# Staging of the Wq chunks in the attention phase: ring slots, the split of the head sums over the second tile, and the wait before the next keys block

A Trainium2 kernel in raw Bass, reviewed for correctness before it was run.

## The reference

~~~python
import numpy as np
import jax
import jax.numpy as jnp
def _softmax(x, axis=-1):
    return jax.nn.softmax(x, axis=axis)
def _gelu(x):
    return jax.nn.gelu(x, approximate=True)
def _silu(x):
    return jax.nn.silu(x)
def _sigmoid(x):
    return jax.nn.sigmoid(x)
def _layernorm(x, axis=-1, eps=1e-05):
    m = jnp.mean(x, axis=axis, keepdims=True)
    v = jnp.var(x, axis=axis, keepdims=True)
    return (x - m) / jnp.sqrt(v + eps)
def _scatter_add(tgt, idx, src, axis=0):
    return tgt.at[idx].add(src)
def _segment_sum(src, seg, n):
    return jax.ops.segment_sum(src, seg, n)
kernel_name = 'mk_perceiver_d1_seqx_r2_d7e19f'
def setup_inputs(seed: int=0):
    np.random.seed(seed)
    _w = jnp.asarray
    def _rec_inputs():
        import jax
        import jax.numpy as jnp
        _rk = jax.random.key(seed)
        x = -7.109e-05 + 0.9999 * jax.random.normal(jax.random.fold_in(_rk, 1), (64, 32, 2048), jnp.float32)
        _lenS = 32 - jax.random.randint(jax.random.fold_in(_rk, 7), (64,), 0, max(1, 32 // 4) + 1, jnp.int32)
        _lenS2 = 257 - jax.random.randint(jax.random.fold_in(_rk, 8), (64,), 0, max(1, 257 // 4) + 1, jnp.int32)
        _ctx_4096P = jax.random.normal(jax.random.fold_in(_rk, 11), (64, 16, 2048), jnp.float32)
        _ctx_4096c = jax.random.dirichlet(jax.random.fold_in(_rk, 511), 0.3 * jnp.ones((16,), jnp.float32), (64, 257))
        _ctx_4096t = jnp.einsum('bsk,bkd->bsd', _ctx_4096c, _ctx_4096P)
        _ctx_4096t = _ctx_4096t * jax.lax.rsqrt(jnp.mean(jnp.square(_ctx_4096t)) + 1e-12) * 0.953939
        ctx_4096 = -0.00010331 + 0.999899 * (_ctx_4096t + 0.3 * jax.random.normal(jax.random.fold_in(_rk, 611), (64, 257, 2048), jnp.float32))
        return (x, ctx_4096)
    x, ctx_4096 = _rec_inputs()
    def _L0_xattn_setup():
        import jax, jax.numpy as jnp
        import numpy as np
        key = jax.random.key(seed)
        k1, k2 = jax.random.split(key)
        B, Lq, Lk, D = (16, 512, 1024, 2048)
        query = jax.random.normal(k1, (B, Lq, D), dtype=jnp.float32)
        key_t = jax.random.normal(k2, (B, Lk, D), dtype=jnp.float32)
        return {'query': query, 'key': key_t}
    _L0_xattn_all = _L0_xattn_setup()
    _L0_xattn_in = {k: v for k, v in _L0_xattn_all.items() if k in ()}
    del _L0_xattn_all
    def _L0_attn_setup():
        import jax, jax.numpy as jnp
        import numpy as np
        EMB_DIM = 2048
        N_HEADS = 32
        QKV_DIM = EMB_DIM // N_HEADS
        B, S = (4, 2048)
        key = jax.random.key(seed)
        ks = jax.random.split(key, 7)
        std = 1.0 / np.sqrt(EMB_DIM)
        x = jax.random.normal(ks[0], (B, S, EMB_DIM), dtype=jnp.float32)
        Wq = jax.random.normal(ks[1], (EMB_DIM, QKV_DIM, N_HEADS), dtype=jnp.float32) * std
        bq = jnp.zeros((QKV_DIM, N_HEADS), dtype=jnp.float32)
        Wk = jax.random.normal(ks[2], (EMB_DIM, QKV_DIM, 1), dtype=jnp.float32) * std
        bk = jnp.zeros((QKV_DIM, 1), dtype=jnp.float32)
        Wv = jax.random.normal(ks[3], (EMB_DIM, QKV_DIM, 1), dtype=jnp.float32) * std
        bv = jnp.zeros((QKV_DIM, 1), dtype=jnp.float32)
        return {'x': x, 'Wq': Wq, 'bq': bq, 'Wk': Wk, 'bk': bk, 'Wv': Wv, 'bv': bv}
    _L0_attn_all = _L0_attn_setup()
    _L0_attn_in = {k: v for k, v in _L0_attn_all.items() if k in ('Wq', 'bq', 'Wk', 'bk', 'Wv', 'bv')}
    del _L0_attn_all
    def _L0_ffn_setup():
        import jax, jax.numpy as jnp
        import numpy as np
        OUT, IN, GROUP = (2048, 2048, 32)
        NGROUPS = OUT * IN // GROUP
        key = jax.random.key(seed)
        k1, k2, k3, k4 = jax.random.split(key, 4)
        x = jax.random.normal(k1, (4, 1024, IN), dtype=jnp.float32)
        weight_q3 = jax.random.randint(k2, (NGROUPS, GROUP), 0, 8, dtype=jnp.int32)
        ranges = jnp.sort(jax.random.normal(k3, (NGROUPS, 2), dtype=jnp.float32), axis=-1)
        weight_ranges = ranges.astype(jnp.float16)
        bias = jax.random.normal(k4, (OUT,), dtype=jnp.float16)
        return {'x': x, 'weight_q3': weight_q3, 'weight_ranges': weight_ranges, 'bias': bias}
    _L0_ffn_all = _L0_ffn_setup()
    _L0_ffn_in = {k: v for k, v in _L0_ffn_all.items() if k in ('weight_q3', 'weight_ranges', 'bias')}
    del _L0_ffn_all
    return {'x': x, 'ctx_4096': ctx_4096, 'L0_attn_Wq': _L0_attn_in['Wq'], 'L0_attn_bq': _L0_attn_in['bq'], 'L0_attn_Wk': _L0_attn_in['Wk'], 'L0_attn_bk': _L0_attn_in['bk'], 'L0_attn_Wv': _L0_attn_in['Wv'], 'L0_attn_bv': _L0_attn_in['bv'], 'L0_ffn_weight_q3': _L0_ffn_in['weight_q3'], 'L0_ffn_weight_ranges': _L0_ffn_in['weight_ranges'], 'L0_ffn_bias': _L0_ffn_in['bias']}
def reference(x, ctx_4096, L0_attn_Wq, L0_attn_bq, L0_attn_Wk, L0_attn_bk, L0_attn_Wv, L0_attn_bv, L0_ffn_weight_q3, L0_ffn_weight_ranges, L0_ffn_bias):
    import jax
    import jax.numpy as jnp
    def _L0_xattn_ref(query, key):
        import jax, jax.numpy as jnp
        import numpy as np
        a = jnp.einsum('bqd,bkd->bqk', query, key)
        e = jax.nn.softmax(a, axis=-1)
        c = jnp.einsum('bqk,bkd->bqd', e, key)
        return c
    def _L0_attn_ref(x, Wq, bq, Wk, bk, Wv, bv):
        import jax, jax.numpy as jnp
        import numpy as np
        EMB_DIM = 2048
        N_HEADS = 32
        QKV_DIM = EMB_DIM // N_HEADS
        B, S = (4, 2048)
        q = jnp.einsum('bsD,Ddh->bsdh', x, Wq) + bq
        k = (jnp.einsum('bsD,Ddh->bsdh', x, Wk) + bk)[..., 0]
        v = (jnp.einsum('bsD,Ddh->bsdh', x, Wv) + bv)[..., 0]
        qkv_dim = q.shape[-2]
        n_heads = q.shape[-1]
        scale = 1.0 / jnp.sqrt(jnp.asarray(qkv_dim, dtype=q.dtype))
        scores = jnp.einsum('bsdh,bse->bsde', q, k) * scale
        p = jax.nn.softmax(scores, axis=-1)
        o = jnp.einsum('bsde,bse->bsd', p, v)
        out = jnp.broadcast_to(o[..., None], o.shape + (n_heads,))
        return out.reshape(x.shape[:-1] + (qkv_dim * n_heads,))
    def _L0_ffn_ref(x, weight_q3, weight_ranges, bias):
        import jax, jax.numpy as jnp
        import numpy as np
        OUT, IN, GROUP = (2048, 2048, 32)
        NGROUPS = OUT * IN // GROUP
        r = weight_ranges.astype(jnp.float32)
        x_min = r[:, 0:1]
        x_max = r[:, 1:2]
        w = weight_q3.astype(jnp.float32) / 7.0 * (x_max - x_min) + x_min
        w = w.reshape(OUT, IN)
        out = jnp.einsum('bsi,oi->bso', x, w) + bias.astype(jnp.float32)
        return out
    x = x + _L0_xattn_ref(_layernorm(x, axis=-1), ctx_4096)
    x = x + _L0_attn_ref(_layernorm(x, axis=-1), L0_attn_Wq, L0_attn_bq, L0_attn_Wk, L0_attn_bk, L0_attn_Wv, L0_attn_bv)
    x = x + _L0_ffn_ref(_layernorm(x, axis=-1), L0_ffn_weight_q3, L0_ffn_weight_ranges, L0_ffn_bias)
    return x
_drawn_inputs = setup_inputs
def setup_inputs(seed=0):
    import zlib
    import numpy as np
    out = dict(_drawn_inputs(seed))
    spreads = {'L0_attn_bq': (0.0, 0.1), 'L0_attn_bk': (0.0, 0.1), 'L0_attn_bv': (0.0, 0.1)}
    factors = {}
    for name, (base, spread) in spreads.items():
        noise = np.random.default_rng([zlib.crc32(name.encode()), seed]).standard_normal(out[name].shape)
        drawn = base * np.exp(spread * noise) if base else spread * noise
        out[name] = jnp.asarray(drawn.astype(out[name].dtype))
    for name, factor in factors.items():
        out[name] = (out[name] * factor).astype(out[name].dtype)
    return out
~~~

## The kernel before

This version passed the check below.

Parts that the change does not touch are left out, as marked.

~~~python
from contextlib import ExitStack
import concourse.bass as bass
from concourse import mybir
F32 = mybir.dt.float32
F16 = mybir.dt.float16
BF16 = mybir.dt.bfloat16
I32 = mybir.dt.int32
NS = 4
LEVELS = 7.0
ALU = mybir.AluOpType
ACT = mybir.ActivationFunctionType
AX = mybir.AxisListType
P = 128
EPS = 1e-5
LO = 2048.0
class Shared:
    def __init__(self, xa, x2, last, row_slots, xb, w_low_last, prod, w_high_last, keysT, w_high_2, xn1T, step_of, least_of, rng,
                 qkv, top, den, num, rden, o, q_rows, ranges, rng_loaded, rows_loaded, range_step, ranges_ready,
                 scaled, w_ready):
        self.xa, self.x2 = xa, x2
        self.last, self.row_slots = last, row_slots
        self.xb, self.w_low_last = xb, w_low_last
# ... lines 23 to 29 left out
        self.scaled, self.w_ready = scaled, w_ready
def wait(eng, sem, value):
    if isinstance(value, int) and value <= 0:
        return
# ... lines 34 to 36 left out
def at(eng, value):
    return value if isinstance(value, int) else eng.snap(value)
def late(i, turns):
    return not isinstance(i, int) or i >= turns
# ... lines 41 to 47 left out
def build(nc, x, ctx_kv, Wq, bq, Wk, bk, Wv, bv, q3, ranges, bias, out):
    B, Q, D = x.shape
    K = ctx_kv.shape[1]
    DH, H = Wq.shape[1], Wq.shape[2]
    NB = P // Q
    NT = B // NB
    DC = D // P
    KC = K // P
    DB = D // 512
    CPB = 512 // P
    NW = 3 * DH
    GROUP = q3.shape[1]
    G = D // GROUP
# ... lines 61 to 63 left out
    x2_dram = nc.dram_tensor("x2_scratch", (B * Q, D), F32).ap()
    with ExitStack() as ctx:
        def sb(name, shape, dt):
            return ctx.enter_context(nc.sbuf_tensor(name, shape, dt))
        def sem(name):
            return ctx.enter_context(nc.semaphore(name))
# ... lines 70 to 72 left out
        OT = D // P
# ... lines 74 to 76 left out
        prod = sb("prod", [P, 2 * D], F32)
        xn1T = sb("xn1T", [P, DC, P], F32)
        keysT = sb("keysT", [P, 2 * D], F32)
        steps = xn1T[:].rearrange("p c n -> p (c n)")
        shared = Shared(
# ... lines 82 to 105 left out
            w_ready=sem("w_ready"))
        attention(nc, ident, consts, consts_ready, x_tok, ctx_kv, Wq, bq, Wk, bk, Wv, bv, x2_dram, shared,
                  NT, NB, Q, D, DC, KC, DB, CPB, DH, H, NW, GROUP, G)
        feed_forward(nc, ident, consts, x2_dram, bias, out_tok, shared, NT, D, DC, DB, CPB, DH, H, GROUP, G)
EARLY_ROWS = 8
def row_slot(t):
    return t % 4 if t < EARLY_ROWS else t % 2
def rows_landed(t):
    return 16 * (t // 4 + 1 if t < EARLY_ROWS else (t - EARLY_ROWS) // 2 + EARLY_ROWS // 4 + 1)
def scale_rows(nc, dve, w, t, GROUP, G):
    rows = w.row_slots[row_slot(t)]
    dve.wait_ge(w.rows_loaded[row_slot(t)], rows_landed(t))
    nc.vector.tensor_tensor(rows.rearrange("p (g r) -> p g r", r=GROUP),
                            rows.bitcast(I32).rearrange("p (g r) -> p g r", r=GROUP),
                            w.step_of[:, t, :].unsqueeze(2).broadcast_to((P, G, GROUP)),
                            ALU.mult).then_inc(w.scaled, 1)
def add_least(nc, pool, w, t, GROUP, G):
    pool.wait_ge(w.scaled, t + 1)
    rows = w.row_slots[row_slot(t)].rearrange("p (g r) -> p g r", r=GROUP)
    nc.gpsimd.tensor_tensor(rows, rows, w.least_of[:, t, :].unsqueeze(2).broadcast_to((P, G, GROUP)),
                            ALU.add).then_inc(w.w_ready, 1)
def norm_factors(nc, pool, link, stats, factors, consts):
    v, y, a, r, nb = (factors[:, n:n + 1] for n in range(5))
    minus_half, eps, three_halves, minus_one = (consts[:, n:n + 1] for n in range(4))
    link(nc.gpsimd.tensor_tensor(v, stats[:, 1:2], eps, ALU.add))
    link(nc.gpsimd.tensor_tensor(y, v, minus_half, ALU.pow))
    link(nc.gpsimd.tensor_tensor(a, y, y, ALU.mult))
    link(nc.gpsimd.tensor_tensor(a, a, v, ALU.mult))
    link(nc.gpsimd.tensor_tensor(a, a, minus_half, ALU.mult))
    link(nc.gpsimd.tensor_tensor(a, a, three_halves, ALU.add))
    link(nc.gpsimd.tensor_tensor(r, y, a, ALU.mult))
    link(nc.gpsimd.tensor_tensor(a, stats[:, 0:1], r, ALU.mult))
    return nc.gpsimd.tensor_tensor(nb, a, minus_one, ALU.mult)
NORM_LINKS = 8
NORM_CONSTS = (-0.5, EPS, 1.5, -1.0)
CONSTS_READY = 6
def attention(nc, ident, consts, consts_ready, x_tok, ctx_kv, Wq, bq, Wk, bk, Wv, bv, x2_dram, shared,
              NT, NB, Q, D, DC, KC, DB, CPB, DH, H, NW, GROUP, G):
    SCALE = float(DH) ** -0.5
    DS = DH // NS
    K0 = KC * P
    WRING, W_LAST = 4, 12
    XN2_PAIR = 4
    PROJECT_AT = 8
    PV_ORDER = tuple(range(1, DB)) + (0,)
    EXP_AFTER = (1, 3, 5, 7)
    W_EARLY, W_HALF, W_MORE = 2, 4, 6
    with ExitStack() as ctx:
        def sb(name, shape, dt=F32):
            return ctx.enter_context(nc.sbuf_tensor(name, shape, dt))
        def psum(name, shape):
            return ctx.enter_context(nc.psum_tensor(name, shape, F32))
        def sem(name):
            return ctx.enter_context(nc.semaphore(name))
        xa, xb, xn1T, last, prod = shared.xa, shared.xb, shared.xn1T, shared.last, shared.prod
        qkv, top, den, num, rden, o = shared.qkv, shared.top, shared.den, shared.num, shared.rden, shared.o
        keys = sb("keys", [P, DB + 1, NB, KC, 512])
        xn = sb("xn", [P, D])
        xn2T = sb("xn2T", [P, DC, P])
        keysT = shared.keysT.rearrange("p (r b k) -> p r b k", b=NB, k=K0)
        wqkv = sb("wqkv", [P, DC, NW])
        bias_qkv = sb("bias_qkv", [P, NW])
        wstage = ([prod[:, 2 * h:2 * h + 2].rearrange("p s q k -> p (s q k)") for h in range(2)]
                  + [keys[:, 0, 2 * h:2 * h + 2].rearrange("p b c n -> p (b c n)") for h in range(2)])
        junk = sb("junk", [P, D], BF16)
        probs = sb("probs", [P, K0])
        probsT = sb("probsT", [P, KC, P])
        bn1 = sb("bn1", [P, DB, 6])
        bn2 = sb("bn2", [P, DB, 6])
        mv1 = sb("mv1", [P, 2])
        mv2 = sb("mv2", [P, 2])
        nf1 = sb("nf1", [P, 5])
        nf2 = sb("nf2", [P, 5])
        s_last = sb("s_last", [P, 2])
        row = sb("row", [P, 8])
        kext = sb("kext", [P, 2])
        qlow = sb("qlow", [P, DH])
        bank = [psum(f"bank{n}", [P, 512]) for n in range(4)]
        scores = psum("scores", [P, 512])
        pvb = [psum(f"pv{n}", [P, 512]) for n in range(2)]
        qkv_sums = psum("qkv_sums", [P, 512])
        x_loaded = [sem(f"x_loaded{n}") for n in range(2)]
        last_loaded = [sem(f"last_loaded{n}") for n in range(2)]
        keys_loaded = [sem(f"keys_loaded{n}") for n in range(DB + 1)]
        w_loaded = [sem(f"w_loaded{n}") for n in range(WRING)]
        small_loaded = sem("small_loaded")
        wkv_loaded = sem("wkv_loaded")
        w_summed = sem("w_summed")
        bank_full = [sem(f"bank_full{n}") for n in range(4)]
        bank_emptied = [sem(f"bank_emptied{n}") for n in range(4)]
# ... lines 196 to 199 left out
        probsT_read = sem("probsT_read")
        pv_filled = sem("pv_filled")
        pv_emptied = sem("pv_emptied")
        stats1_ready = sem("stats1_ready")
        stats2_ready = sem("stats2_ready")
        factors1_ready = sem("factors1_ready")
        factors2_ready = sem("factors2_ready")
        xn1_ready = sem("xn1_ready")
        xn2_ready = sem("xn2_ready")
        last_scored = sem("last_scored")
        negmax_ready = sem("negmax_ready")
        probs_ready = sem("probs_ready")
        residual_ready = sem("residual_ready")
        top_ready = sem("top_ready")
        prod_ready = sem("prod_ready")
        exp_ready = sem("exp_ready")
        den_ready = sem("den_ready")
        weighted_ready = sem("weighted_ready")
        num_ready = sem("num_ready")
        o_ready = sem("o_ready")
        x2_ready = sem("x2_ready")
        x2_stored = [sem(f"x2_stored{n}") for n in range(2)]
        softmax_step = sem("softmax_step")
        dve_passed = sem("dve_passed")
        sp_passed = sem("sp_passed")
        top_step = sem("top_step")
        ext_step = sem("ext_step")
        bn1_step = sem("bn1_step")
        bn2_step = sem("bn2_step")
        rden_step = sem("rden_step")
        bias_step = sem("bias_step")
        outer_step = sem("outer_step")
        norm1_step = sem("norm1_step")
        norm2_step = sem("norm2_step")
        def w_slot(c):
            return c % WRING if c < W_LAST else c % 2
        def w_landed(c):
            return 16 * (c // WRING + 1 if c < W_LAST else W_LAST // WRING + (c - W_LAST) // 2 + 1)
        def xn1_use(i):
            return 1 if isinstance(i, int) and i == 0 else i * 10
        def pair_use(i, j):
            if isinstance(i, int) and i == 0:
                return j + 2
            return i * 10 + (j + 1 if j < XN2_PAIR else j + 2)
        def xn2_use(i):
            return i * 10 + (XN2_PAIR + 1) if not isinstance(i, int) or i < NT else i * 10
        def tiles(eng, tile):
            tile(0, 0)
            tile(1, 1)
            with eng.Fori(1, NT // 2 - 1) as j:
                tile(j * 2, 0)
                tile(j * 2 + 1, 1)
            tile(NT - 2, 0)
            tile(NT - 1, 1)
        def landed(i, p):
            return i * 8 + (16 - 8 * p)
        def slot(d, p):
            return DB if d == 0 and p == 1 else d
        def keys_landed(i, p, d):
            return landed(i, p) * NB if d == 0 else (i + 1) * (16 * NB)
        block = ctx.enter_context(nc.Block())
        @block.sync
        def _(sp):
            def load_x(i, p, freed=0):
                row0 = at(sp, i * P)
                wait(sp, residual_ready, freed)
                sp.dma_start(xa[:, p, :], x_tok[bass.ds(row0, P), :]).then_inc(x_loaded[p], 16)
            def load_last(i, p):
                batch = [at(sp, i * NB + b) for b in range(NB)]
                wait(sp, residual_ready, i - 1)
                for b in range(NB):
                    sp.dma_start(last[b * Q:(b + 1) * Q, p, :],
# ... lines 272 to 276 left out
                                 ctx_kv[bass.ds(batch[b], 1), 0:K0, d * 512:(d + 1) * 512]
                                 .rearrange("a (c p) n -> p (a c) n", p=P)
                                 ).then_inc(keys_loaded[slot(d, p)], 16)
            def load_first(i, p):
                batch = [at(sp, i * NB + b) for b in range(NB)]
                wait(sp, pv_filled, i * DB - DB)
                pass_by(sp, sp_passed)
                load_block(i, p, 0, batch)
            def load_others(i, p):
                batch = [at(sp, i * NB + b) for b in range(NB)]
                for n, d in enumerate(PV_ORDER[:-1]):
                    wait(sp, pv_filled, i * DB + (n + 1 - DB))
                    pass_by(sp, sp_passed)
                    load_block(i, p, d, batch)
            def store_x2(m, p):
                row0 = at(sp, m * P)
                wait(sp, x2_ready, m + 1)
                sp.dma_start(x2_dram[bass.ds(row0, P), :], xb[:, p, :]).then_inc(x2_stored[p], 16)
            load_x(0, 0)
            load_first(0, 0)
            load_others(0, 0)
            load_last(0, 0)
            load_x(1, 1)
            load_last(1, 1)
            load_first(1, 1)
            def tile(i, p):
                if late(i, 2):
                    store_x2(i - 2, p)
                if not isinstance(i, int) or i + 1 < NT:
                    load_others(i + 1, 1 - p)
                if not isinstance(i, int) or i + 2 < NT:
                    load_x(i + 2, p, freed=i + 1)
                    load_last(i + 2, p)
                    if isinstance(i, int) and i == 0:
                        sp.wait_ge(w_summed, W_LAST)
                    load_first(i + 2, p)
            tiles(sp, tile)
            sp.wait_ge(residual_ready, NT - 1)
            sp.dma_start(shared.rng, shared.ranges).then_inc(shared.rng_loaded, 16)
            sp.dma_start(last[:, 0, :].bitcast(I32), shared.q_rows[0]).then_inc(shared.rows_loaded[0], 16)
            sp.wait_ge(residual_ready, NT)
            sp.dma_start(last[:, 1, :].bitcast(I32), shared.q_rows[1]).then_inc(shared.rows_loaded[1], 16)
            sp.wait_ge(chunk_scored, NT * DC)
            for t in (2, 3):
                sp.dma_start(shared.row_slots[t].bitcast(I32), shared.q_rows[t]).then_inc(shared.rows_loaded[t], 16)
            for p in range(2):
                sp.wait_ge(x2_stored[p], 16 * (NT // 2 - 1))
        @block.tensor
        def _(pe):
            def turn(n, s, blocks):
                wait(pe, bank_emptied[s], n - 1)
                for j, block_in in enumerate(blocks):
                    mm = nc.tensor.transpose(bank[s][:, j * P:(j + 1) * P], block_in, ident[:])
                mm.then_inc(bank_full[s], 1)
            def turn_tokens(n, source):
                for u in range(4):
                    turn(n, u, [source[:, (4 * u + j) * P:(4 * u + j + 1) * P] for j in range(4)])
            def turn_chunk(i, p, c):
                block_slot = slot(c // CPB, p)
                if c % CPB == 0:
                    pe.wait_ge(keys_loaded[block_slot], keys_landed(i, p, c // CPB))
                for h in range(2):
                    turn(pair_use(i, c // 2), 2 * (c % 2) + h,
                         [keys[:, block_slot, 2 * h + b, kc, (c % CPB) * P:(c % CPB + 1) * P]
                          for b in range(2) for kc in range(KC)])
            def score_chunk(i, c):
                if c == 0:
                    wait(pe, probsT_read, i)
                if c % 4 == 0:
                    pe.wait_ge(bank_emptied[c // 4], xn1_use(i))
                for h in range(2):
                    pe.wait_ge(bank_emptied[2 * (c % 2) + h], pair_use(i, c // 2))
                for b in range(NB):
                    mm = nc.tensor.matmul(scores[b * Q:(b + 1) * Q, 0:K0], xn1T[:, c, b * Q:(b + 1) * Q],
                                          keysT[:, c % 4, b, :], start=(c == 0), stop=(c == DC - 1))
                mm.then_inc(chunk_scored, 1)
            def project(i):
                wait(pe, qkv_read, i - 1)
                for u in range(4):
                    pe.wait_ge(bank_emptied[u], xn2_use(i))
                for c in range(DC):
                    mm = nc.tensor.matmul(qkv_sums[:, 0:NW], xn2T[:, c, :], wqkv[:, c, :],
                                          start=(c == 0), stop=(c == DC - 1))
                mm.then_inc(qkv_done, 1)
            def turn_xn1(i):
# ... lines 362 to 367 left out
            def tile(i, p):
                for c in range(DC):
                    if c + 2 < DC:
                        turn_chunk(i, p, c + 2)
                    if c + 2 == 2 * XN2_PAIR - 1 and late(i, 1):
# ... lines 373 to 388 left out
                for n, d in enumerate(PV_ORDER):
                    wait(pe, pv_emptied, i * DB + (n - 1))
                    for kc in range(KC):
                        for b in range(NB):
# ... lines 393 to 397 left out
                if second:
                    pe.wait_ge(w_summed, DC)
                    pe.wait_ge(wkv_loaded, 32)
                    project(1)
# ... lines 402 to 410 left out
        def _(act):
# ... lines 412 to 420 left out
            def empty_chunk(i, c):
                wait(act, chunk_scored, i * DC + (c - 3))
                for h in range(2):
                    empty(pair_use(i, c // 2), 2 * (c % 2) + h,
                          keysT[:, c % 4, 2 * h:2 * h + 2, :].rearrange("p b k -> p (b k)"))
            def tile(i, p):
                for c in range(DC):
                    if c >= 2:
                        empty_chunk(i, c)
# ... lines 430 to 433 left out
                act.wait_ge(negmax_ready, i + 1)
                wait(act, probsT_done, i)
                nc.scalar.activation(probs[:], scores[:, 0:K0], ACT.Exp, bias=row[:, 1:2],
                                     accum_out=row[:, 2:3]).then_inc(probs_ready, 1)
# ... lines 438 to 453 left out
        def _(dve):
            def stats1(i, p):
                dve.wait_ge(x_loaded[p], landed(i, p))
                wait(dve, factors1_ready, i)
                for d in range(DB):
                    nc.vector.bn_stats(bn1[:, d], xa[:, p, d * 512:(d + 1) * 512]).then_inc(bn1_step, 1)
                dve.wait_ge(bn1_step, (i + 1) * DB)
                pass_by(dve, dve_passed)
                nc.vector.bn_aggr(mv1[:], bn1[:].rearrange("p d s -> p (d s)")).then_inc(stats1_ready, 1)
            def normalise(i, factors_ready, xn_ready, target, source, factors):
                dve.wait_ge(factors_ready, i + 1)
                nc.vector.tensor_scalar(target, source, factors[:, 3:4], factors[:, 4:5], ALU.mult,
                                        ALU.add).then_inc(xn_ready, 1)
            def qkv_out(i, p):
                q, k = qkv[:, p, 0:DH], qkv[:, p, DH:2 * DH]
                dve.wait_ge(qkv_done, i)
                nc.vector.tensor_tensor(qkv[:, p], qkv_sums[:, 0:NW], bias_qkv[:], ALU.add).then_inc(qkv_read, 1)
                dve.wait_ge(qkv_read, i)
                nc.vector.tensor_reduce(kext[:, 0:1], k, AX.X, ALU.max).then_inc(ext_step, 1)
                nc.vector.tensor_reduce(kext[:, 1:2], k, AX.X, ALU.min).then_inc(ext_step, 1)
                dve.wait_ge(ext_step, i * 2)
                nc.vector.tensor_scalar(qlow[:], q, kext[:, 1:2], None, ALU.mult).then_inc(top_step, 1)
                dve.wait_ge(top_step, i)
                nc.vector.scalar_tensor_tensor(top[:, p], q, kext[:, 0:1], qlow[:],
                                               ALU.mult, ALU.max).then_inc(top_ready, 1)
            def sum_probs(m, s):
                dve.wait_ge(exp_ready, m * NS + (s + 1))
                nc.vector.tensor_reduce(den[:, s * DS:(s + 1) * DS], prod[:, s], AX.X,
                                        ALU.add).then_inc(den_ready, 1)
            def sum_weighted(m, s):
                dve.wait_ge(weighted_ready, m * NS + (s + 1))
                nc.vector.tensor_reduce(num[:, s * DS:(s + 1) * DS], prod[:, s], AX.X,
                                        ALU.add).then_inc(num_ready, 1)
            def finish_self(m):
                dve.wait_ge(den_ready, m * NS + NS)
                nc.vector.reciprocal(rden[:], den[:]).then_inc(rden_step, 1)
                dve.wait_ge(rden_step, m + 1)
                dve.wait_ge(num_ready, m * NS + NS)
                nc.vector.tensor_tensor(o[:], num[:], rden[:], ALU.mult).then_inc(o_ready, 1)
            def sum_heads(c):
                dve.wait_ge(w_loaded[w_slot(c)], w_landed(c))
                nc.vector.tensor_reduce(wqkv[:, c, 0:DH],
                                        wstage[w_slot(c)].rearrange("p (d h) -> p d h", h=H),
                                        AX.X, ALU.add).then_inc(w_summed, 1)
            def score_last(i, p):
                dve.wait_ge(last_loaded[p], i * (8 * NB) + (16 - 8 * p) * NB)
                dve.wait_ge(xn1_ready, i + 1)
                nc.vector.tensor_tensor_reduce(out=junk[:], in0=xn[:], in1=last[:, p, :], scale=1.0,
                                               scalar=0.0, op0=ALU.mult, op1=ALU.add,
                                               accum_out=s_last[:, p:p + 1]).then_inc(last_scored, 1)
            def tile(i, p):
                link = chain(dve, softmax_step, i * 4)
                more = not isinstance(i, int) or i + 1 < NT
                if isinstance(i, int) and i == 1:
                    for c in range(W_EARLY):
                        sum_heads(c)
                if late(i, 2):
                    sum_probs(i - 2, 0)
                    sum_probs(i - 2, 1)
                    sum_weighted(i - 2, 0)
                    sum_probs(i - 2, 2)
                    sum_weighted(i - 2, 1)
                    sum_probs(i - 2, 3)
                    sum_weighted(i - 2, 2)
                    sum_weighted(i - 2, 3)
                    finish_self(i - 2)
                if more:
                    stats1(i + 1, 1 - p)
                if late(i, 2):
                    qkv_out(i, 1 - p)
                if more:
                    dve.wait_ge(bank_full[3], xn2_use(i) if late(i, 1) else xn1_use(i))
                    dve.wait_ge(last_scored, i + 1)
                    normalise(i + 1, factors1_ready, xn1_ready, xn[:], xa[:, 1 - p, :], nf1)
                    if late(i, 1):
                        score_last(i + 1, 1 - p)
                if isinstance(i, int) and i == 1:
                    for c in range(W_EARLY, W_HALF):
                        sum_heads(c)
                dve.wait_ge(chunk_scored, (i + 1) * DC)
                wait(dve, probs_ready, i * 2)
                link(nc.vector.tensor_reduce(row[:, 0:1], scores[:, 0:K0], AX.X, ALU.max))
                dve.wait_ge(last_scored, i + 1)
# ... lines 537 to 546 left out
                if isinstance(i, int) and i == 1:
                    for c in range(W_HALF, W_MORE):
                        sum_heads(c)
                dve.wait_ge(residual_ready, i + 1)
                wait(dve, factors2_ready, i)
                for n, d in enumerate(PV_ORDER):
                    part = xb[:, p, d * 512:(d + 1) * 512]
# ... lines 554 to 561 left out
                if isinstance(i, int) and i == 1:
                    for c in range(W_MORE, DC):
                        sum_heads(c)
                if isinstance(i, int) and i == NT - 1:
# ... lines 566 to 575 left out
                if isinstance(i, int) and i == 0:
                    score_last(1, 1)
                dve.wait_ge(last_scored, i + 2 if more else NT)
                normalise(i, factors2_ready, xn2_ready, xn[:], xb[:, p, :], nf2)
                if isinstance(i, int) and i == 1:
# ... lines 581 to 596 left out
        def _(pool):
            def factors(i, step, mv, nf, stats_ready, factors_ready, xn_ready):
                link = chain(pool, step, i * NORM_LINKS)
                pool.wait_ge(stats_ready, i + 1)
                wait(pool, xn_ready, i)
                norm_factors(nc, pool, link, mv, nf, consts).then_inc(factors_ready, 1)
            def product(m, p, s):
                n = m * NS + (s + 1)
                S = prod[:, s]
# ... lines 606 to 611 left out
            def weigh(m, p, s):
                pool.wait_ge(den_ready, m * NS + (s + 1))
                S = prod[:, s]
                nc.gpsimd.tensor_tensor(S, S, qkv[:, p, 2 * DH:3 * DH].unsqueeze(1).broadcast_to((P, DS, DH)),
                                        ALU.mult).then_inc(weighted_ready, 1)
            def products(m, p, slices):
                pool.wait_ge(top_ready, m + 1)
                for s in slices:
                    product(m, p, s)
            def add_self(m, p):
                pool.wait_ge(o_ready, m + 1)
                rows = xb[:, p, :].rearrange("p (d h) -> p d h", h=H)
                nc.gpsimd.tensor_tensor(rows, rows,
                                        o[:].unsqueeze(2).broadcast_to((P, DH, H)),
                                        ALU.add).then_inc(x2_ready, 1)
            def tile(i, p):
                for s in range(NS):
                    weigh(i - 2, p, s)
                add_self(i - 2, p)
                if not isinstance(i, int) or i + 1 < NT:
                    factors(i + 1, norm1_step, mv1, nf1, stats1_ready, factors1_ready, xn1_ready)
                products(i - 1, 1 - p, range(NS))
                factors(i, norm2_step, mv2, nf2, stats2_ready, factors2_ready, xn2_ready)
            nc.gpsimd.memset(ident[:], 0.0).then_inc(consts_ready, 1)
            for n, value in enumerate(NORM_CONSTS):
                nc.gpsimd.memset(consts[:, n:n + 1], value).then_inc(consts_ready, 1)
            pool.wait_ge(consts_ready, CONSTS_READY - 1)
            nc.gpsimd.affine_select(out=ident[:], in_=ident[:], compare_op=ALU.not_equal, fill=1.0, base=0,
                                    pattern=[[-1, P]], channel_multiplier=1).then_inc(consts_ready, 1)
            pool.dma_start(xb[:, 0, :], bq.rearrange("d h -> (d h)").unsqueeze(0).broadcast_to((P, DH * H))
                           ).then_inc(small_loaded, 16)
            pool.dma_start(bias_qkv[:, DH:2 * DH], bk.rearrange("d o -> o d").broadcast_to((P, DH))
                           ).then_inc(small_loaded, 16)
            pool.dma_start(bias_qkv[:, 2 * DH:3 * DH], bv.rearrange("d o -> o d").broadcast_to((P, DH))
                           ).then_inc(small_loaded, 16)
            def load_w(c):
                wait(pool, w_summed, c - (WRING if c < W_LAST + 2 else 2) + 1)
                if c == 2:
                    pool.wait_ge(pv_filled, DB)
                pool.dma_start(wstage[w_slot(c)], Wq[c * P:(c + 1) * P].rearrange("p d h -> p (d h)")
                               ).then_inc(w_loaded[w_slot(c)], 16)
            factors(0, norm1_step, mv1, nf1, stats1_ready, factors1_ready, xn1_ready)
            factors(1, norm1_step, mv1, nf1, stats1_ready, factors1_ready, xn1_ready)
            pool.dma_start(wqkv[:, :, DH:2 * DH], Wk.rearrange("(c p) d o -> p c (d o)", p=P)
                           ).then_inc(wkv_loaded, 16)
            pool.dma_start(wqkv[:, :, 2 * DH:3 * DH], Wv.rearrange("(c p) d o -> p c (d o)", p=P)
                           ).then_inc(wkv_loaded, 16)
            for c in range(2):
                load_w(c)
            factors(0, norm2_step, mv2, nf2, stats2_ready, factors2_ready, xn2_ready)
            for c in range(2, W_HALF):
                load_w(c)
            factors(2, norm1_step, mv1, nf1, stats1_ready, factors1_ready, xn1_ready)
            for c in range(W_HALF, DC):
                load_w(c)
            factors(1, norm2_step, mv2, nf2, stats2_ready, factors2_ready, xn2_ready)
            products(0, 0, range(NS))
            with pool.Fori(1, NT // 2 - 1) as j:
                tile(j * 2, 0)
                tile(j * 2 + 1, 1)
            tile(NT - 2, 0)
            tile(NT - 1, 1)
            add_least(nc, pool, shared, 0, GROUP, G)
            for s in range(NS):
                weigh(NT - 2, 0, s)
def feed_forward(nc, ident, consts, x2_dram, bias, out_tok, shared, NT, D, DC, DB, CPB, DH, H, GROUP, G):
    SCALE = float(DH) ** -0.5
    DS = DH // NS
    SELF_ADDS = (5, 11)
    SELF_PRODUCTS = (5, 6, 7, 8)
    SELF_EXPS = (5, 6, 7, 8)
    SELF_SUMS = {5: (0,), 6: (1,), 7: (2,), 8: (3,), 10: (4, 5), 11: (6, 7)}
    SELF_WEIGHS = {9: (0, 1), 10: (2, 3)}
    SELF_FINISH = 11
    SELF_STORES = (7, 12)
    OT = D // P
    with ExitStack() as ctx:
        def sb(name, shape, dt=F32):
            return ctx.enter_context(nc.sbuf_tensor(name, shape, dt))
        def sem(name):
            return ctx.enter_context(nc.semaphore(name))
        w_high = [sb(f"w_high{d}", [P, DC, 512], F16)[:] for d in range(2)] + [shared.w_high_2, shared.w_high_last]
        w_low = [sb(f"w_low{d}", [P, DC, 512], F16)[:] for d in range(DB - 1)] + [shared.w_low_last]
        bias_row = sb("bias_row", [P, D], F16)
        xn3 = sb("xn3", [P, D])
        row_slots = shared.row_slots
        def x2(i, p):
            return shared.x2[:, p, :] if isinstance(i, int) and i < 2 else shared.last[:, p, :]
        xb, qkv, top, prod = shared.xb, shared.qkv, shared.top, shared.prod
        den, num, rden, o = shared.den, shared.num, shared.rden, shared.o
        x_high = sb("x_high", [P, 2, DC, P], F16)
        x_low = sb("x_low", [P, 2, DC, P], F16)
        x_small = sb("x_small", [P, 2, DC, P], F16)
        bn3 = sb("bn3", [P, DB, 6])
        mv3 = sb("mv3", [P, 2])
        nf3 = sb("nf3", [P, 5])
        bank = [ctx.enter_context(nc.psum_tensor(f"turned{n}", [P, 512], F32)) for n in range(4)]
        y = [ctx.enter_context(nc.psum_tensor(f"y{n}", [P, 512], F32)) for n in range(DB)]
# ... lines 710 to 738 left out
        TPB = CPB
# ... lines 740 to 749 left out
        def rows_use(t):
            return t + 1 if t < TPB else t + 3
        def rows_beside(d, p):
            t = TPB * (d + 1) + 2 * p
            if d == DB - 1:
                return (), ()
            if d == 0:
                return ((t - 1,), (t, t + 1)) if p == 1 else ((), (t,))
            return (t,), (t + 1,)
        def token_use(i):
            return TPB + 1 + i if isinstance(i, int) and i < 2 else i + (OT + 1)
        block = ctx.enter_context(nc.Block())
        @block.sync
        def _(sp):
# ... lines 764 to 772 left out
            def load_rows(t):
                sp.wait_ge(turned_full[3], rows_use(t - (4 if t < EARLY_ROWS + 2 else 2)))
                sp.dma_start(row_slots[row_slot(t)].bitcast(I32), shared.q_rows[t]
                             ).then_inc(shared.rows_loaded[row_slot(t)], 16)
# ... lines 777 to 799 left out
        def _(pe):
            def turn(n, s, blocks):
                wait(pe, turned_emptied[s], n - 1)
                for j, block_in in enumerate(blocks):
                    mm = nc.tensor.transpose(bank[s][:, j * P:(j + 1) * P], block_in, ident[:])
# ... lines 805 to 813 left out
            def product(p, d, bank_of, filled, halfway=()):
                wait(pe, y_emptied, filled - (DB - 1))
                for c in range(DC):
                    if c == DC // 2:
                        for t in halfway:
                            turn_rows(t)
# ... lines 820 to 823 left out
                    mm = nc.tensor.matmul(y[bank_of][:], x_small[:, p, c, :], w_low[d][:, c, :],
                                          start=False, stop=(c == DC - 1))
                mm.then_inc(y_filled, 1)
            for t in range(TPB):
                turn_rows(t)
            turn_tokens(0)
            for d in range(DB):
                for u in range(4):
                    pe.wait_ge(turned_emptied[u], rows_use(TPB * (d + 1) - 1))
                for p in range(2):
                    pe.wait_ge(small_ready, p + 1)
                    product(p, d, (2 * d + p) % DB, 2 * d + p, halfway=rows_beside(d, p)[0])
                    if p == 0 and d in (0, DB - 1):
                        turn_tokens(1 if d == 0 else 2)
                    for t in rows_beside(d, p)[1]:
                        turn_rows(t)
# ... lines 840 to 877 left out
        def _(dve):
            def stats(i, p):
                dve.wait_ge(x2_loaded[p], landed(i, p))
                wait(dve, factors3_ready, i)
                for d in range(DB):
                    nc.vector.bn_stats(bn3[:, d], x2(i, p)[:, d * 512:(d + 1) * 512]).then_inc(bn3_step, 1)
# ... lines 884 to 886 left out
            def normalise(i, p):
                dve.wait_ge(factors3_ready, i + 1)
                if late(i, 1):
                    dve.wait_ge(turned_full[3], token_use(i - 1) if isinstance(i, int) else i + OT)
                nc.vector.tensor_scalar(xn3[:], x2(i, p), nf3[:, 3:4], nf3[:, 4:5], ALU.mult,
                                        ALU.add).then_inc(xn3_ready, 1)
            def token_low(i, p):
                for u in range(4):
                    dve.wait_ge(high_ready, 4 * (token_use(i) - 1) + u + 1 if isinstance(i, int)
                                else i * 4 + (4 * OT + u + 1))
                    part = slice(4 * u, 4 * u + 4)
                    nc.vector.tensor_tensor(x_low[:, p, part, :].rearrange("p c n -> p (c n)"), bank[u][:],
# ... lines 899 to 915 left out
            def sum_self(s):
                if s < NS:
                    dve.wait_ge(before_rden, 1)
                    dve.wait_ge(self_exps, s + 1)
                    nc.vector.tensor_reduce(den[:, s * DS:(s + 1) * DS], prod[:, s], AX.X,
                                            ALU.add).then_inc(self_summed, 1)
                else:
                    s -= NS
                    dve.wait_ge(before_ready, 1)
# ... lines 925 to 989 left out
        def _(pool):
            def factors(i):
                link = chain(pool, norm3_step, i * NORM_LINKS)
                pool.wait_ge(stats3_ready, i + 1)
                wait(pool, xn3_ready, i)
                norm_factors(nc, pool, link, mv3, nf3, consts).then_inc(factors3_ready, 1)
            def add_bias(i, p):
# ... lines 997 to 1002 left out
            def product(s):
                S = prod[:, s]
# ... lines 1005 to 1010 left out
            def weigh(s):
                pool.wait_ge(self_summed, s + 1)
                S = prod[:, s]
# ... lines 1014 to 1044 left out
_INS = ["x", "ctx_4096", "L0_attn_Wq", "L0_attn_bq", "L0_attn_Wk", "L0_attn_bk", "L0_attn_Wv", "L0_attn_bv",
        "L0_ffn_weight_q3", "L0_ffn_weight_ranges", "L0_ffn_bias"]
def kernel(**inputs):
# ... lines 1048 to 1052 left out
    for name in _INS:
        a = np.ascontiguousarray(inputs[name])
        arrays[name] = a
        args.append(nc.dram_tensor(name, a.shape, mybir.dt.from_np(a.dtype), kind="ExternalInput").ap())
    shape = arrays["x"].shape
    out = nc.dram_tensor("out", shape, F32, kind="ExternalOutput").ap()
# ... lines 1059 to 1061 left out
~~~

## The change

The change simplifies how the sixteen chunks of Wq are staged and summed over heads. All chunks now rotate through the same four slots, two in `prod` and two in keys slot 0, instead of the last four falling back to the two `prod` slots. The sync queue therefore holds the next d=0 keys block until all sixteen chunks are summed. Two more head sums move ahead of the second tile's PV work, so fewer remain after it.

~~~diff
--- before.py
+++ after.py
@@ -143,14 +143,14 @@
               NT, NB, Q, D, DC, KC, DB, CPB, DH, H, NW, GROUP, G):
     SCALE = float(DH) ** -0.5
     DS = DH // NS
     K0 = KC * P
-    WRING, W_LAST = 4, 12
+    WRING = 4
     XN2_PAIR = 4
     PROJECT_AT = 8
     PV_ORDER = tuple(range(1, DB)) + (0,)
     EXP_AFTER = (1, 3, 5, 7)
-    W_EARLY, W_HALF, W_MORE = 2, 4, 6
+    W_EARLY, W_HALF, W_MORE = 2, 4, 8
     with ExitStack() as ctx:
         def sb(name, shape, dt=F32):
             return ctx.enter_context(nc.sbuf_tensor(name, shape, dt))
         def psum(name, shape):
@@ -230,12 +230,8 @@
         bias_step = sem("bias_step")
         outer_step = sem("outer_step")
         norm1_step = sem("norm1_step")
         norm2_step = sem("norm2_step")
-        def w_slot(c):
-            return c % WRING if c < W_LAST else c % 2
-        def w_landed(c):
-            return 16 * (c // WRING + 1 if c < W_LAST else W_LAST // WRING + (c - W_LAST) // 2 + 1)
         def xn1_use(i):
             return 1 if isinstance(i, int) and i == 0 else i * 10
         def pair_use(i, j):
             if isinstance(i, int) and i == 0:
@@ -307,9 +303,9 @@
                 if not isinstance(i, int) or i + 2 < NT:
                     load_x(i + 2, p, freed=i + 1)
                     load_last(i + 2, p)
                     if isinstance(i, int) and i == 0:
-                        sp.wait_ge(w_summed, W_LAST)
+                        sp.wait_ge(w_summed, DC)
                     load_first(i + 2, p)
             tiles(sp, tile)
             sp.wait_ge(residual_ready, NT - 1)
             sp.dma_start(shared.rng, shared.ranges).then_inc(shared.rng_loaded, 16)
@@ -490,11 +486,11 @@
                 dve.wait_ge(rden_step, m + 1)
                 dve.wait_ge(num_ready, m * NS + NS)
                 nc.vector.tensor_tensor(o[:], num[:], rden[:], ALU.mult).then_inc(o_ready, 1)
             def sum_heads(c):
-                dve.wait_ge(w_loaded[w_slot(c)], w_landed(c))
+                dve.wait_ge(w_loaded[c % WRING], 16 * (c // WRING + 1))
                 nc.vector.tensor_reduce(wqkv[:, c, 0:DH],
-                                        wstage[w_slot(c)].rearrange("p (d h) -> p d h", h=H),
+                                        wstage[c % WRING].rearrange("p (d h) -> p d h", h=H),
                                         AX.X, ALU.add).then_inc(w_summed, 1)
             def score_last(i, p):
                 dve.wait_ge(last_loaded[p], i * (8 * NB) + (16 - 8 * p) * NB)
                 dve.wait_ge(xn1_ready, i + 1)
@@ -644,13 +640,13 @@
                            ).then_inc(small_loaded, 16)
             pool.dma_start(bias_qkv[:, 2 * DH:3 * DH], bv.rearrange("d o -> o d").broadcast_to((P, DH))
                            ).then_inc(small_loaded, 16)
             def load_w(c):
-                wait(pool, w_summed, c - (WRING if c < W_LAST + 2 else 2) + 1)
+                wait(pool, w_summed, c - WRING + 1)
                 if c == 2:
                     pool.wait_ge(pv_filled, DB)
-                pool.dma_start(wstage[w_slot(c)], Wq[c * P:(c + 1) * P].rearrange("p d h -> p (d h)")
-                               ).then_inc(w_loaded[w_slot(c)], 16)
+                pool.dma_start(wstage[c % WRING], Wq[c * P:(c + 1) * P].rearrange("p d h -> p (d h)")
+                               ).then_inc(w_loaded[c % WRING], 16)
             factors(0, norm1_step, mv1, nf1, stats1_ready, factors1_ready, xn1_ready)
             factors(1, norm1_step, mv1, nf1, stats1_ready, factors1_ready, xn1_ready)
             pool.dma_start(wqkv[:, :, DH:2 * DH], Wk.rearrange("(c p) d o -> p c (d o)", p=P)
                            ).then_inc(wkv_loaded, 16)
~~~

## The check

The check is the build for the chip, then a run in the instruction-level simulator with its race detector on. The run must end, and the outputs must be finite and agree with the reference within bounds. The ways it can end:

A. it passes
B. a data race: two accesses to the same memory (SBUF, PSUM or DRAM) that nothing orders, a PSUM bank conflict among them
C. a semaphore race: a wait that different increments can meet, or an increment or clear that is not ordered with a wait and can change what the wait sees
D. deadlock or hang: instructions wait on each other for ever, whether the build finds the cycle, the simulator stops, or the run times out
E. NaN or inf turns up in an output or on the way
F. wrong values: finite, but they differ from the reference by more than the check allows
G. a read of memory that was never written or still holds another tile's data, or an access out of bounds
H. the build refuses the kernel: no space, an operand or instruction that the hardware rules do not allow, or a check of the builder such as low-precision accumulation
I. the chip stops the program with an error

## The review, before the run

The sizes taken from the code are NB=4, KC=2, DC=16, DB=4, DH·H=2048 and WRING=4. Slots 0 and 1 are the halves of `prod`. Slots 2 and 3 are `keys[:, 0, 0:2]` and `keys[:, 0, 2:4]`, each 2·2·512 = 2048 words, which together fill keys slot 0.

**Keys slot 0 against its next owner.** Chunks 14 and 15 now land in slots 2 and 3, so keys slot 0 is in use until the last sum. The next writer is `load_first(2, 0)`, since `slot(0, 0)` is 0. It now sits behind `sp.wait_ge(w_summed, DC)`. All increments of `w_summed` shown come from DVE's `sum_heads`. A value of 16 means every sum has finished reading, and each sum waited for its own DMA. Writes and reads of the slot are therefore both ordered before the keys load. Tile 1 keeps its d=0 block in slot DB, so it never touches slot 0. Tile 0's last reads of slot 0 come before `pool.wait_ge(pv_filled, DB)`, because PV_ORDER puts d=0 last.

**Ring reuse.** `wait(pool, w_summed, c - WRING + 1)` gives no wait for c=0..3, then 1 for c=4, 3 for c=6, 9 for c=12 and 12 for c=15. Each is exactly the completion of sum c−4, the previous reader of that slot. `16 * (c // WRING + 1)` gives 16, 32, 48, 64 per slot semaphore. At most one DMA per semaphore is in flight, so no wait can be met by another chunk's increments.

**Deadlock through the stronger SP wait.** This place deserves the least trust. SP stalls in tile 0 until sum 15, and DVE issues sums 8..15 only after tile 1's PV section.
- What DVE needs from SP's `tile(0, 0)` to get there is `load_others(1, 1)`, `load_x(2, 0)` and `load_last(2, 0)`. All are queued before the wait. They serve tile 1's keys, `stats1(2, 0)` and `score_last(2, 0)`.
- PE's place for turning tile 2's first chunks is not shown; ahead of tile 1's PV it would close a cycle. The old code would have had the same cycle: it needed 12 sums with only `W_MORE` = 6 before the PV section, and it passed.
- Sums 12..15 follow sum 11 in the same DVE loop. They depend only on Pool's consecutive `load_w` calls, which depend only on earlier sums. The extra four sums add no edge back to SP.

**W_MORE 6 to 8.** DVE now waits for loads 6 and 7 before its own wait for `residual_ready` of tile 1. Those loads need `w_summed` of 3 and 4, met by sums 0..3 earlier in the same tile. Pool must first pass `factors(0, norm2…)`, the `pv_filled` wait and `factors(2, norm1…)`. These need tile 0's PV and stats2, `xn1_ready` ≥ 2 from tile 0, and `stats1(2, 0)`, which DVE issues earlier in tile 1. The three split ranges still cover 0..15 exactly once with the first, `range(W_EARLY)`.

**`prod` reuse.** Pool's `products(0, 0, …)` stands after all `load_w` calls and waits `top_ready`. That follows `project(1)`, which waits `w_summed` ≥ DC. The slices are free by then.

**Other checks.**
- PE's `pe.wait_ge(w_summed, DC)` still sees a full `wqkv`.
- keys_loaded[0] needs 128 for tile 2; the two `load_first` calls give 64 + 64.
- The visible uses of `W_LAST`, `w_slot` and `w_landed` are all replaced; `DC` is a parameter of `attention`.
- Shapes, dtypes, allocations and the reduction are unchanged, so build rules, space and numerics stay as they were. Each `wqkv[:, c, 0:DH]` is written once from its own chunk.

Chances: A 0.93, B 0.02, C 0.01, D 0.025, E 0.002, F 0.005, G 0.003, H 0.004, I 0.001.
Forecast: A

## The result

The version passed the check.

## Why

The change touches these shared things: the two staging slots in keys slot 0, the two in `prod`, the counter `w_summed` and the `w_loaded` semaphores of the slots.

**Keys slot 0.** Chunks 14 and 15 now go to slots 14 % 4 = 2 and 15 % 4 = 3, the halves of `keys[:, 0]`. Before the change they went to `prod`, and keys slot 0 held its last chunks with 10 and 11.
- The next owner is `load_first(2, 0)`, whose target is `slot(0, 0)` = 0.
- It follows `sp.wait_ge(w_summed, DC)` in SP's program. The sixteenth increment of `w_summed` comes when sum 15 has finished reading, and sum 15 waited for its own DMA.
- The raised number belongs to the new ring. With the old 12 kept, chunks 14 and 15 could still be unsummed when the keys load was released: load 14 needs 11 sums and load 15 needs 12. The keys DMA on SP and the Wq DMAs on Pool would then write the same bytes with nothing between them.
- At the early end, the unchanged `pool.wait_ge(pv_filled, DB)` keeps chunk 2 and later ones out until tile 0's PV has finished with slot 0.

**The ring.** `wait(pool, w_summed, c - WRING + 1)` makes load c wait for sum c−4, the previous reader of the same slot. Each slot takes four chunks, and `16 * (c // WRING + 1)` asks for 16, 32, 48, 64. A slot has one DMA in flight at a time, so each total has one meaning. A wait lower by one would let load c overwrite chunk c−4 during its sum.

**The longer SP wait.** In SP's code the waiter stands in `tile(0, 0)` after `load_others(1, 1)`, `load_x(2, 0)` and `load_last(2, 0)`, and before `load_first(2, 0)`. The holder is DVE's last loop of sums in tile 1, after its pass over `PV_ORDER`. SP waits for DVE there, so DVE must not need anything behind SP's wait.
- `stats1(2, 0)` needs 32 on `x_loaded[0]`, given by the loads of tiles 0 and 2.
- `score_last(2, 0)` needs 128 on `last_loaded[0]`, and `load_last(2, 0)` is already issued.
- PE's first turns of tile 2 are in lines left out. The earlier version decides this: it also held `load_first(2, 0)` until 12 sums, with only 6 before the PV section, and it passed. Sums 12 to 15 add only Pool's loads, which wait on earlier sums.

**Two more sums before PV.** In tile 1 DVE runs sums 0 and 1, then `stats1(2, 0)`, the normalisation of tile 2, sums 2 and 3, and now sums 4 to 7. Loads 4 and later stand on Pool after `factors(2, norm1_step, ...)`, which needs that `stats1`. It is already issued when sum 4 waits. Raising `W_EARLY` above 4 instead would place sum 4 before `stats1(2, 0)`: DVE would wait for load 4, and Pool, ahead of load 4, would wait for DVE's statistics.

**`prod`.** Chunks 12 and 13 are its last. `products(0, 0, range(NS))` follows every `load_w` and waits for `top_ready`, which follows PE's wait for all sixteen sums.

The pass does not show whether the change is faster, and no run of the new ring with the old wait of 12 is shown.

## On a chip

The skill's page on DMA says a DMA's data has landed only at the full increment of 16, and that two DMAs in flight on one semaphore can satisfy a wait early; by the code each `w_loaded` semaphore has one DMA in flight and waits for full multiples of 16. Speed on the chip, including the effect of holding SP until all sixteen sums, is open, since no timing is shown.

## The review in hindsight

The review was right. Two steps decided it. It matched the longer stay of Wq chunks in keys slot 0 to the raised wait, noting that the slot "is in use until the last sum". It then settled the possible deadlock without the PE lines that are left out, by noting that the earlier version "needed 12 sums with only `W_MORE` = 6 before the PV section, and it passed".

The counts it gave agree with the code: waits of 1, 3, 9 and 12 for chunks 4, 6, 12 and 15, and 128 on `keys_loaded[0]` for tile 2. It did not work out what would follow if the wait had stayed at 12, which is the contrast that shows why the two edits belong together. That is an omission, and it did not affect the forecast.

## What to carry to other kernels

When a staging ring keeps a borrowed buffer longer, find the next owner of that buffer and check that its wait counts the last use under the new slot rule. When a wait on an in-order queue is raised, list everything queued behind it and check that the engine doing the counting needs none of it, directly or through another engine, before the new count. Where code is hidden, an earlier passing version with the same wait at a lower count is evidence on a deadlock question; check that its count, too, was reached only after the point in doubt, and that the added increments bring no new dependency.
